# A change to a kernel

A Trainium2 kernel in raw Bass. Each change is traced through the code before it is run; then its result is given, and at the end why.

## The kernel

This version passes the check below. Parts that the changes do not touch are left out, as marked.

~~~python
import concourse.bass as bass
from concourse import mybir
from contextlib import ExitStack, contextmanager
F32 = mybir.dt.float32
F32R = mybir.dt.float32r
U8 = mybir.dt.uint8
ALU = mybir.AluOpType
ACT = mybir.ActivationFunctionType
AX = mybir.AxisListType
class Chain:
    def __init__(self, eng, sem):
        self.eng, self.sem, self.base, self.n = eng, sem, 1, 0
    def link(self, ins):
        self.n += 1
        ins.then_inc(self.sem, 1)
        self.eng.wait_ge(self.sem, self.base + self.n)
# ... lines 17 to 24 left out
class RoutingAhead:
    def __init__(self, nc, name, ctx, x_shape, router_t, bias, logits):
        B, M, D = x_shape
        P = 128
        KD, E = D // P, router_t.shape[1]
# ... lines 30 to 37 left out
    def load(self, eng):
        E = self.experts
# ... lines 40 to 42 left out
def perceiver_attention(nc, ctx_rows, ctx_cols, x_in, keep_mask, ln_cols, wq, wkv, wout,
                        ln_o_g, ln_o_b, gate, x_out, ahead):
    B, M, D = x_in.shape
    N = ctx_rows.shape[1]
    P = 128
    HD = 64
    INNER = wq.shape[1]
    PAIRS = INNER // P
    HALF = INNER // 2
    KD = D // P
    KEYS = N + M
    CT = (N + P - 1) // P
    FULL, REST = N // CT, N % CT
# ... lines 56 to 67 left out
    HB = B // 2
# ... lines 69 to 72 left out
    SCALE = HD ** -0.5
    QP = PAIRS // 2
    HM = HB * M
    with ExitStack() as ctx:
        def sb(name, shape, dt=F32, where=ctx):
            return where.enter_context(nc.sbuf_tensor("a_" + name, shape, dt))
        def ps(name, shape):
# ... lines 80 to 87 stand in the diff
        wv_hi = sb("wv_hi", [P, KD, INNER], F32R)
        wv_lo = sb("wv_lo", [P, KD, INNER], F32R)
        wout_sb = sb("wout_sb", [P, PAIRS, D])
        rows = sb("rows", [P, CT, D])
        kvin_hi = [sb("kvin_hi0", [P, KD, KEYS], F32R)]
        with ExitStack() as early:
            kvin_raw = [sb("kvin_raw0", [P, KD, KEYS], where=early)]
        kvin_lo = [sb("kvin_lo0", [P, KD, KEYS], F32R)]
        with ExitStack() as early:
            qs_hi = sb("qs_hi", [P, HB, PAIRS, M], F32R, where=early)
            qs_lo = sb("qs_lo", [P, HB, PAIRS, M], F32R, where=early)
        kvin_hi.append(sb("kvin_hi1", [P, KD, KEYS], F32R))
        with ExitStack() as early:
            kvin_raw.append(sb("kvin_raw1", [P, KD, KEYS], where=early))
# ... lines 102 to 115 stand in the diff
        mask_u8 = sb("mask_u8", [P, N], U8)
        mask_add = sb("mask_add", [P, KEYS])
        res = sb("res", [P, D])
        xn_t = sb("xn_t", [P, KD, M])
# ... lines 120 to 143 left out
        norm_dram = nc.dram_tensor("a_norm_dram", [B, N, 2], F32, kind="Internal").ap()
        spread_norm = rows[:, :, :].rearrange("p t d -> p (t d)")[:, 0:2 * N].rearrange("p (n s) -> p n s", s=2)
# ... lines 146 to 149 left out
        cols_loaded = sem("cols_loaded")
        o_gain_loaded = sem("o_gain_loaded")
        stage = [wout_sb[:, :, :].rearrange("p k n -> p (k n)")[:, INNER * n:INNER * n + INNER] for n in range(KD)]
        w_loaded = [sem(f"w_loaded{n}") for n in range(2 * KD)]
# ... lines 154 to 159 stand in the diff
        res_loaded = sem("res_loaded")
        res_done = sem("res_done")
        o_gain_done = sem("o_gain_done")
        x_stored = sem("x_stored")
        const_done = sem("const_done")
# ... lines 165 to 171 left out
        norm_loaded = sem("norm_loaded")
        ctx_loaded = sem("ctx_loaded")
        scaled_done = sem("scaled_done")
# ... lines 175 to 183 left out
        lt_hi_done = sem("lt_hi_done")
        lt_lo_done = sem("lt_lo_done")
        lt_stored = sem("lt_stored")
        lt_loaded = sem("lt_loaded")
# ... lines 188 to 194 stand in the diff
        vt_loaded = sem("vt_loaded")
        k_ready = sem("k_ready")
        k_hi_done = sem("k_hi_done")
        kv_free = [sem(f"kv_free{n}") for n in range(2)]
# ... lines 199 to 209 left out
        x_done = sem("x_done")
        xn_done = sem("xn_done")
        xt_ready = sem("xt_ready")
        routed = sem("routed")
# ... lines 214 to 219 stand in the diff
        GAINED = [[], [], [0], [1], [2, 3], [], [], []]
        SPLIT = [[], [], [], [0], [1], [2, 3], [], []]
        def extras(i, hp):
            own = OWN if i else FIRST_OWN
# ... lines 224 to 231 left out
        def turned(i, hp):
            return [j for j, at in ((i - 2, 1), (i - 1 if i == B - 1 else -1, 7)) if j >= 0 and hp == at]
        def led(i, hp):
            return [j for j, at in ((i - 2, 4),) if j >= 0 and hp == at]
# ... lines 236 to 249 left out
        for part in range(2):
            take(kv_use, ("k", 0, part))
        for i in range(B):
            for hp in range(PAIRS):
# ... lines 254 to 262 left out
                if n + 1 < PAIRS * B:
                    for part in range(2):
                        take(kv_use, ("k", n + 1, part))
# ... lines 266 to 285 left out
        def q_bank(u):
            ring = Q_RING[u]
            if ring in ("t", "o"):
                return t_ps if ring == "t" else o_ps
            n = int(ring[-1])
            return kv_ps[:, n, :] if ring[0] == "k" else l_bank(n)
# ... lines 292 to 300 left out
        def _(sp):
            def load_rows(b):
                sp.dma_start(rows[0:FULL, :, :], ctx_rows[b, 0:FULL * CT, :].rearrange("(t p) d -> p t d", p=FULL)).then_inc(rows_loaded, 16)
                sp.dma_start(rows[FULL:RP, 0:REST, :], ctx_rows[b, FULL * CT:N, :].rearrange("(p t) d -> p t d", t=REST)).then_inc(rows_loaded, 16)
            def load_context(b):
                sp.dma_start(kvin_raw[b % 2][:, :, 0:N], ctx_cols[b]).then_inc(ctx_loaded, 16)
            def store_norm(b):
                sp.wait_ge(norm_ready, b + 1)
                sp.dma_start(norm_dram[b, 0:FULL * CT, :].rearrange("(t p) s -> p t s", p=FULL), mean_var[0:FULL, 0:CT, :]).then_inc(norm_stored, 16)
                sp.dma_start(norm_dram[b, FULL * CT:N, :].rearrange("(p t) s -> p t s", t=REST), mean_var[FULL:RP, 0:REST, :]).then_inc(norm_stored, 16)
            def load_norm(b):
                sp.wait_ge(norm_stored, 32 * (b + 1))
                sp.dma_start(spread_norm, norm_dram[b:b + 1, 0:N, :].to_broadcast([P, N, 2])).then_inc(norm_loaded, 16)
            def load_mask(b):
                sp.dma_start(mask_u8[0:M, :], keep_mask[b, :].rearrange("(a n) -> a n", a=1).to_broadcast([M, N])).then_inc(mask_loaded, 16)
            def load_latents(b):
                if b == 0:
                    for dst, src in ((kvin_hi, lt_hi), (kvin_lo, lt_lo)):
                        sp.dma_start(dst[0][:, :, N:KEYS].bitcast(F32), src[:, :, 0:M].bitcast(F32)).then_inc(lt_loaded, 16)
                    return
                for dst, src in ((kvin_hi, lt_dram_hi), (kvin_lo, lt_dram_lo)):
                    for first, end, at in ((0, M, N),) if b % 2 == 0 else ((0, HD, KEYS - HD), (HD, M, N)):
                        sp.dma_start(dst[b % 2][:, :, at:at + end - first].bitcast(F32), src[:, :, M * b + first:M * b + end].rearrange("k p m -> p k m")).then_inc(lt_loaded, 16)
            def load_queries(b):
                sp.dma_start(q_hi[:, :, :].bitcast(F32), q_dram_hi[b]).then_inc(q_loaded, 16)
                sp.dma_start(q_lo[:, :, :].bitcast(F32), q_dram_lo[b]).then_inc(q_loaded, 16)
# ... lines 327 to 335 stand in the diff
            for h in range(2):
                for p in PARTS:
                    sp.dma_start(lat[p, HB * h:HB * h + HB, :], x_in[HB * h:HB * h + HB, p, :].rearrange("b p d -> p b d")).then_inc(l_loaded[h], 16)
            sp.dma_start(cols[:, :, :], ln_cols).then_inc(cols_loaded, 16)
            sp.dma_start(wq_sb[:, :, :], wq.rearrange("(k p) n -> p k n", p=P)).then_inc(wq_loaded, 16)
# ... lines 341 to 347 left out
            load_norm(0)
            for t, src in ((gain_o, ln_o_g), (bias_o, ln_o_b)):
                sp.dma_start(t[:, :], src.rearrange("(a n) -> a n", a=1).to_broadcast([P, D])).then_inc(o_gain_loaded, 16)
            sp.dma_start(tanh_g[:, :], gate.to_broadcast([P, 1])).then_inc(o_gain_loaded, 16)
# ... lines 352 to 372 stand in the diff
            wait_read(sp, *(("tail", u) for u in range(TAILS)))
            sp.dma_start(vt_dram.rearrange("u p d -> p u d"), wout_sb[:, :, :]).then_inc(vt_stored, 16)
            sp.wait_ge(vt_stored, 16)
            sp.dma_start(wout_sb[:, :, :], wout.rearrange("(k p) n -> p k n", p=P)).then_inc(wout_loaded, 16)
            sp.wait_ge(zero_v, 1)
            for b in range(B):
# ... lines 379 to 399 left out
                if b + 2 < B:
                    sp.wait_ge(scaled_done, KD * (b + 2))
# ... lines 402 to 412 left out
        def _(pool):
            pool.sem_inc(pool_chain, 1)
            own = Chain(pool, pool_chain)
            nc.gpsimd.memset(ident[:, :], 0.0).then_inc(const_done, 1)
            nc.gpsimd.memset(eps[:, :], EPS).then_inc(const_done, 1)
            pool.wait_ge(const_done, 1)
# ... lines 419 to 434 stand in the diff
            pool.wait_ge(o_gain_done, 2)
            def add_bias(b):
                pool.wait_ge(res_loaded, 16 * (b + 1))
                nc.gpsimd.tensor_tensor(res[0:M, :], res[0:M, :], bias_o[0:M, :], ALU.add).then_inc(res_done, 1)
            for b in range(B):
                if b + 1 < B:
                    scale(b + 1)
                add_bias(b)
        @block.scalar
        def _(act):
            act.wait_ge(const_done, 2)
            nc.scalar.activation(warm[:, :], eps[:, :], ACT.Sqrt, bias=eps[:, :])
            dev = [0]
            def deviations(first, end):
                dev[0] += 1
                act.wait_ge(var_done, dev[0])
                nc.scalar.activation(std[:, first:end], mean_var[:, first:end, 1], ACT.Sqrt, bias=eps[:, :]).then_inc(std_done, 1)
            def prepare(p, k):
                act.wait_ge(in_done, KD * p + k + 1)
                nc.scalar.activation(kvin_hi[p % 2][:, k, 0:N], kvin_raw[p % 2][:, k, 0:N], ACT.Copy).then_inc(in_hi_done, 1)
# ... lines 455 to 462 stand in the diff
                half, t = divmod(v, END)
                n = KROWS[t]
                act.wait_ge(v_ready, TAILS + VS * i + v + 1)
                if v == 0 and i == 0:
# ... lines 467 to 469 left out
                nc.scalar.activation(v_sb[0:n, half, t, :], kv_bank("v", i, v)[0:n, 0:HALF], ACT.Copy).then_inc(kv_sem("v", i, v), 1)
            def tail_values(u):
                act.wait_ge(v_ready, u + 1)
                nc.scalar.activation(wout_sb[:, u, :], kv_bank("tail", u), ACT.Copy).then_inc(kv_sem("tail", u), 1)
            def keys(n, part):
                c, w = PART[part]
                act.wait_ge(k_ready, 2 * n + part + 1)
                if n:
                    act.wait_ge(s_ready, 2 * n)
                nc.scalar.activation(k_hi[:, c:c + w], kv_bank("k", n, part)[:, 0:w], ACT.Copy).then_inc(k_hi_done, 1)
            def move_t(n, x):
# ... lines 481 to 484 left out
                nc.scalar.activation(probs_t[:, x, M * a:M * b], turned_bank(x, 0), ACT.Copy).then_inc(ta_done, 1)
            def move_next(b):
# ... lines 487 to 489 left out
                nc.scalar.activation(xn_t[:, :, :], turn_bank(b).rearrange("p (k q) -> p k q", q=P)[:, :, 0:M], ACT.Copy).then_inc(turn_sem(b), 1)
            def exponent(n, x):
                act.wait_ge(max_done, 2 * n + x + 1)
                nc.scalar.activation(probs[0:M, x, 0:KEYS], probs[0:M, x, 0:KEYS], ACT.Exp, scale=-1.0,
                                     bias=neg_max[0:M, x:x + 1], accum_out=row_sum[0:M, x:x + 1]).then_inc(exp_done, 1)
            def weights(n):
                act.wait_ge(w_loaded[n], 16)
                if n >= KD:
                    act.wait_ge(q_ready, 2 * PAIRS)
                nc.scalar.activation((wk_hi, wv_hi)[n // KD][:, n % KD, :], stage[n % KD], ACT.Copy).then_inc(w_hi_done, 1)
            def high_latents(h):
                for k in range(KD):
                    act.wait_ge(lat_t_done, KD * h + k + 1)
                    nc.scalar.activation(lt_hi[:, k, HM * h:HM * h + HM], lat_t[:, k, HM * h:HM * h + HM], ACT.Copy).then_inc(lt_hi_done, 1)
            def latent_deviations(h):
                b = slice(HB * h, HB * h + HB)
                for step in range(2):
                    act.wait_ge(l_var_done, 2 * h + step + 1)
                    nc.scalar.activation(l_std[0:M, b], l_mean_var[0:M, b, 1] if step == 0 else l_var[0:M, b], ACT.Sqrt, bias=eps[0:M, :]).then_inc(l_std_done, 1)
            def turned_latents(h):
                for k in range(KD):
                    u = KD * h + k
# ... lines 512 to 540 stand in the diff
            keys(0, 0)
            keys(0, 1)
            weights(2 * KD - 1)
            act.wait_ge(o_gain_loaded, 48)
            nc.scalar.activation(tanh_g[:, :], tanh_g[:, :], ACT.Tanh).then_inc(tanh_done, 1)
            for i in range(B):
                for hp in range(PAIRS):
# ... lines 548 to 560 left out
                    if i + 1 < B:
                        for k in SPLIT[hp]:
                            prepare(i + 1, k)
# ... lines 564 to 572 left out
                    for kind, *at in extras(i, hp):
                        {"v": values, "tail": tail_values}[kind](*at)
# ... lines 575 to 585 left out
        def _(pe):
            def three(out, hi_l, lo_l, hi_r, lo_r, first, last):
                nc.tensor.matmul(out, hi_l, hi_r, start=first, stop=False)
                nc.tensor.matmul(out, hi_l, lo_r, start=False, stop=False)
                return nc.tensor.matmul(out, lo_l, hi_r, start=False, stop=last)
# ... lines 591 to 596 left out
            def queries(u):
                h, m = divmod(u, PAIRS)
                pe.wait_ge(lat_t_done, KD * (h + 1))
                pe.wait_ge(wq_loaded, 16)
                if Q_RING[u][0] == "s":
# ... lines 602 to 609 stand in the diff
                n = KROWS[t]
                if half == 0:
                    pe.wait_ge(in_lo_done, KD * (i + 1))
                    if t >= CT - 1:
# ... lines 614 to 616 left out
                r = slice(KFROM[t], KFROM[t] + n)
                c = slice(HALF * half, HALF * half + HALF)
                for k in range(KD):
                    ins = three(out, kvin_hi[i % 2][:, k, r], kvin_lo[i % 2][:, k, r], wv_hi[:, k, c], wv_lo[:, k, c], k == 0, k == KD - 1)
                ins.then_inc(v_ready, 1)
            def tail_values(u):
                pair, half = divmod(u, 2)
                both = slice(M * (2 * pair + 1) - HD, M * (2 * pair + 1) + HD)
                wait_kv("tail", u)
                c = slice(HALF * half, HALF * half + HALF)
                for k in range(KD):
                    ins = three(kv_bank("tail", u), lt_hi[:, k, both], lt_lo[:, k, both], wv_hi[:, k, c], wv_lo[:, k, c], k == 0, k == KD - 1)
                ins.then_inc(v_ready, 1)
            def keys(n, part, ks):
                i, hp = divmod(n, PAIRS)
                c, w = PART[part]
                m = slice(P * hp, P * hp + P)
                if ks[0] == 0:
                    if hp == 0:
                        pe.wait_ge(in_lo_done, KD * (i + 1))
                        if part:
                            pe.wait_ge(lt_loaded, 32 * (i + 1) + 32 * ((i + 1) // 2))
                    if n == 0:
                        pe.wait_ge(q_lo_done, 2 * PAIRS - 1 + part)
                    wait_kv("k", n, part)
                for k in ks:
                    ins = three(kv_bank("k", n, part)[:, 0:w], wk_hi[:, k, m], wk_lo[:, k, m], kvin_hi[i % 2][:, k, c:c + w], kvin_lo[i % 2][:, k, c:c + w],
# ... lines 644 to 646 left out
            def scores(n):
# ... lines 648 to 653 left out
                for c, w in PART:
                    for step, (q, k) in enumerate(((q_hi, k_hi), (q_hi, k_lo), (q_lo, k_hi))):
# ... lines 656 to 660 left out
            def transposes(n, x):
                pe.wait_ge(p_done, 2 * n + x + 1)
                for r in range(2):
# ... lines 664 to 668 left out
                    for t in range(a, b):
                        ins = nc.tensor.transpose(turned_bank(x, r)[:, M * (t - a):M * (t - a) + M], probs[0:M, x, KFROM[t]:KFROM[t] + P], ident[0:M, 0:M])
                    ins.then_inc(t_ready, 1)
            def attend(n):
                i, hp = divmod(n, PAIRS)
                half = hp // QP
                pe.wait_ge(ta_done, 2 * n + 2)
                pe.wait_ge(tb_done, 2 * n + 2)
                if hp % QP == 0:
# ... lines 678 to 680 left out
                for t in range(KT):
                    for x in range(2):
                        c = HD * (2 * (hp % QP) + x)
# ... lines 684 to 725 left out
            def turn_latents(h):
                pe.wait_ge(l_norm_done, HB * (h + 1))
# ... lines 728 to 734 left out
            pe.wait_ge(const_done, 3)
# ... lines 736 to 784 left out
        def _(dve):
            dve.sem_inc(chain, 1)
# ... lines 787 to 807 left out
            def gained(p, k):
                dve.wait_ge(scaled_done, KD * p + k + 1)
                x = kvin_raw[p % 2][:, k, 0:N]
                nc.vector.tensor_scalar(x, x, cols[:, 0, k:k + 1], cols[:, 1, k:k + 1], ALU.mult, ALU.add).then_inc(in_done, 1)
            def prepare(p, k):
                dve.wait_ge(in_hi_done, KD * p + k + 1)
                nc.vector.tensor_tensor(kvin_lo[p % 2][:, k, 0:N], kvin_raw[p % 2][:, k, 0:N], kvin_hi[p % 2][:, k, 0:N].bitcast(F32), ALU.subtract).then_inc(in_lo_done, 1)
            def mask(i):
                dve.wait_ge(mask_loaded, 16 * (i + 1))
                nc.vector.tensor_scalar(mask_add[0:M, 0:N], mask_u8[0:M, :], 1.0, FAR, ALU.subtract, ALU.mult).then_inc(mask_done, 1)
                dve.wait_ge(mask_done, i + 1)
            def queries(u):
                dve.wait_ge(q_hi_done, u + 1)
                src = q_bank(u)[:, 0:HM].rearrange("p (b q) -> p b q", q=M)
                m = u % PAIRS
                nc.vector.scalar_tensor_tensor(qs_lo[:, :, m, :], src, SCALE, qs_hi[:, :, m, :].bitcast(F32), ALU.mult, ALU.subtract).then_inc(q_lo_done, 1)
            def keys(n, part):
                c, w = PART[part]
                dve.wait_ge(k_hi_done, 2 * n + part + 1)
                nc.vector.tensor_tensor(k_lo[:, c:c + w], kv_bank("k", n, part)[:, 0:w], k_hi[:, c:c + w].bitcast(F32),
                                        ALU.subtract).then_inc(kv_sem("k", n, part), 1)
            def maximum(n, x):
# ... lines 830 to 832 left out
                nc.vector.tensor_tensor_reduce(out=probs[0:M, x, 0:KEYS], in0=s_ps[0:M, x, 0:KEYS], in1=mask_add[0:M, :], scale=-1.0,
                                               scalar=3.0e38, op0=ALU.add, op1=ALU.min, accum_out=neg_max[0:M, x:x + 1]).then_inc(max_done, 1)
            def divide(n, x):
                dve.wait_ge(exp_done, 2 * n + x + 1)
                own.link(nc.vector.reciprocal(row_inv[0:M, x:x + 1], row_sum[0:M, x:x + 1]))
                nc.vector.tensor_scalar(probs[0:M, x, 0:KEYS], probs[0:M, x, 0:KEYS], row_inv[0:M, x:x + 1], None, ALU.mult).then_inc(p_done, 1)
# ... lines 839 to 863 left out
            def finish(i):
                y = y_bank(i) if i == B - 1 else tail
                own.link(nc.vector.scalar_tensor_tensor(tail[0:M, :], y[0:M, :], mean_var[0:M, OUT, 0:1], gain_o[0:M, :], ALU.subtract, ALU.mult))
                if i == B - 1:
                    dve.sem_inc(kv_sem("y", i), 1)
                dve.wait_ge(res_done, i + 1)
                nc.vector.scalar_tensor_tensor(tail[0:M, :], tail[0:M, :], rstd[0:M, OUT:OUT + 1], res[0:M, :], ALU.mult, ALU.add).then_inc(x_done, 1)
# ... lines 871 to 876 left out
            def normalise_next(b):
                if b < B - 1:
                    dve.wait_ge(x_stored, 16 * b + 16)
                nc.vector.tensor_scalar(normal_of(b), tail[0:M, :], mean_var[0:M, NEXT_IN, 0:1], rstd[0:M, NEXT_IN:NEXT_IN + 1],
                                        ALU.subtract, ALU.mult).then_inc(xn_done, 1)
# ... lines 882 to 886 left out
            def weights(n):
                dve.wait_ge(w_hi_done, n + 1)
                hi, lo = ((wk_hi, wk_lo), (wv_hi, wv_lo))[n // KD]
                nc.vector.tensor_tensor(lo[:, n % KD, :], stage[n % KD], hi[:, n % KD, :].bitcast(F32), ALU.subtract).then_inc(w_lo_done, 1)
            def low_latents(h):
                for k in range(KD):
                    dve.wait_ge(lt_hi_done, KD * h + k + 1)
                    at = (slice(0, P), k, slice(HM * h, HM * h + HM))
                    nc.vector.tensor_tensor(lt_lo[at], lat_t[at], lt_hi[at].bitcast(F32), ALU.subtract).then_inc(lt_lo_done, 1)
            def latents(h):
                b = slice(HB * h, HB * h + HB)
                dve.wait_ge(l_loaded[h], 32)
                for j in range(HB * h, HB * h + HB):
                    ins = nc.vector.bn_stats(l_stats[0:M, j, :], lat[0:M, j, :])
                own.link(ins)
                for j in range(HB * h, HB * h + HB):
# ... lines 903 to 906 left out
                own.link(nc.vector.tensor_tensor(l_var[0:M, b], l_mean_var[0:M, b, 1], l_rstd[0:M, b], ALU.mult))
                nc.vector.tensor_tensor(l_var[0:M, b], l_var[0:M, b], l_rstd[0:M, b], ALU.mult).then_inc(l_var_done, 1)
                dve.wait_ge(l_std_done, 2 * h + 2)
                own.link(nc.vector.reciprocal(l_std[0:M, b], l_std[0:M, b]))
                own.link(nc.vector.tensor_tensor(l_rstd[0:M, b], l_rstd[0:M, b], l_std[0:M, b], ALU.mult))
# ... lines 912 to 942 stand in the diff
            keys(0, 0)
            keys(0, 1)
            weights(2 * KD - 1)
            dve.wait_ge(const_done, 6)
            def gain_output():
                dve.wait_ge(tanh_done, 1)
                dve.wait_ge(o_gain_loaded, 48)
                for t in (gain_o, bias_o):
                    nc.vector.tensor_scalar(t[:, :], t[:, :], tanh_g[:, 0:1], None, ALU.mult).then_inc(o_gain_done, 1)
            for i in range(B):
                for hp in range(PAIRS):
# ... lines 954 to 993 left out
                    if i + 1 < B:
                        for k in SPLIT[hp]:
                            prepare(i + 1, k)
                        for k in GAINED[hp]:
                            gained(i + 1, k)
# ... lines 999 to 1016 left out
def three(nc, out, left_hi, left_lo, right_hi, right_lo, start, stop):
    nc.tensor.matmul(out, left_hi, right_hi, start=start, stop=False)
    nc.tensor.matmul(out, left_hi, right_lo, start=False, stop=False)
    return nc.tensor.matmul(out, left_lo, right_hi, start=False, stop=stop)
# ... lines 1021 to 1027 left out
class ExpertTensors:
    def __init__(self, nc, name, ctx, B, tokens, D, E, core, last):
        P = 128
        KD, FG = D // P, HIDDEN // E
        def sb(n, shape, dt=F32, where=ctx):
            return where.enter_context(nc.sbuf_tensor(f"{name}_{n}", shape, dt))
# ... lines 1034 to 1049 left out
def gated_experts(nc, name, x_in, routing, pieces, gate, gates, y_pairs, x_out, core, tensors=None, ahead=None, handed=None):
    B, M, D = x_in.shape
    P = 128
    T = B * M
    PAD = B // 2
    KD = D // P
    E = routing.experts
# ... lines 1057 to 1075 left out
    with ExitStack() as ctx:
        def sb(n, shape, dt=F32, where=ctx):
            return where.enter_context(nc.sbuf_tensor(f"{name}_{n}", shape, dt))
        def sem(n):
            return nc.alloc_semaphore(f"{name}_{n}")
# ... lines 1081 to 1101 left out
        HEIGHT = [min(P, T - P * t) for t in range(TILES)]
# ... lines 1103 to 1117 left out
        before, starts_of = (cut(E, E) for _ in range(2))
# ... lines 1119 to 1129 left out
        count, start, end = cut(E), cut(E), cut(E)
# ... lines 1131 to 1133 left out
        H, HT_T, Y = 0, 2, 4
# ... lines 1135 to 1144 left out
        const_done = sem("const_done")
# ... lines 1146 to 1218 left out
        def _(sp):
# ... lines 1220 to 1298 left out
            for t in range(TILES):
                sp.wait_ge(x_done[t], 1)
                row, end = P * t, P * t + HEIGHT[t]
# ... lines 1302 to 1310 left out
        def _(pool):
            for q in range(2):
                pool.sem_inc(wlo_pool[q], LOW0)
            nc.gpsimd.memset(before, 1.0).then_inc(const_done, 1)
            nc.gpsimd.memset(earlier, 1.0).then_inc(const_done, 1)
            nc.gpsimd.memset(ones, 1.0).then_inc(const_done, 1)
            pool.wait_ge(const_done, 3)
            nc.gpsimd.affine_select(out=before, in_=before, compare_op=ALU.is_gt, fill=0.0, base=0,
                                    pattern=[[1, E], [-1, E]], channel_multiplier=0).then_inc(const_done, 1)
            nc.gpsimd.affine_select(out=earlier, in_=earlier, compare_op=ALU.is_gt, fill=0.0, base=0,
                                    pattern=[[1, P]], channel_multiplier=-1).then_inc(const_done, 1)
            for n in range(4):
                nc.gpsimd.memset(sums[n][:, 0:PAD, :], 0.0).then_inc(const_done, 1)
            nc.gpsimd.memset(table[:, :], 0.0).then_inc(const_done, 1)
            nc.gpsimd.memset(ident[:, :], 0.0).then_inc(const_done, 1)
            pool.wait_ge(const_done, 11)
            nc.gpsimd.affine_select(out=ident[:, :], in_=ident[:, :], compare_op=ALU.not_equal, fill=1.0, base=0,
                                    pattern=[[-1, P]], channel_multiplier=1).then_inc(const_done, 1)
            def low_weights(q, first, end):
                for n in range(first, end):
                    g, c = divmod(n, PIECES)
                    if not by_dve(g, c):
                        pool.wait_ge(whi_done[q], n + 1)
                        nc.gpsimd.tensor_tensor(split_dst(wab_lo, wy_lo, c), raw_of(q, n),
                                                split_dst(wab_hi, wy_hi, c).bitcast(F32), ALU.subtract).then_inc(wlo_pool[q], 1)
# ... lines 1336 to 1360 left out
            if handed is not None:
                pool.sem_inc(handed.tail_done, 1)
# ... lines 1363 to 1368 left out
        def _(act):
            def split(q, g, c):
                n = PIECES * g + c
                wait_raw(act, q, n)
                nc.scalar.activation(split_dst(wab_hi, wy_hi, c), raw_of(q, n), ACT.Copy).then_inc(whi_done[q], 1)
# ... lines 1374 to 1377 left out
            def move_tokens(q, s):
                act.wait_ge(st_ready[q], s + 1)
                nc.scalar.activation(x_hi[:, s, :, :], token_bank(s).rearrange("p (k q) -> p k q", q=P), ACT.Copy).then_inc(xhi_done[q], 1)
            def high_hidden(q, g, s):
                act.wait_ge(t_ready[q], SIZE[q] * g + s + 1)
                nc.scalar.activation(ht_hi[:, s, :, :], banks[:, HT_T + s % 2, 0:FG].rearrange("p (f t) -> p f t", t=P),
                                     ACT.Copy).then_inc(hi_done[q], 1)
# ... lines 1385 to 1406 left out
            act.wait_ge(const_done, 11)
# ... lines 1408 to 1428 left out
            for t in HELPED:
                n = HEIGHT[t]
                act.wait_ge(y_loaded[t], 16)
                nc.scalar.activation(y_got[0:n, t, 1, :], y_got[0:n, t, 1, :], ACT.Copy, scale=by_tile[0:n, t, 1:2]).then_inc(y_scaled, 1)
        @block.tensor
        def _(pe):
            pe.wait_ge(const_done, 5)
# ... lines 1436 to 1454 left out
            pe.wait_ge(const_done, 12)
# ... lines 1456 to 1544 left out
        def _(dve):
            dve.sem_inc(chain, 1)
            for q in range(2):
                dve.sem_inc(h_done[q], H0)
                dve.sem_inc(lo_done[q], LO0)
                dve.sem_inc(add_done[q], ADD0)
                dve.sem_inc(wlo_dve[q], LOW0)
            own = Chain(dve, chain)
            dve.wait_ge(const_done, 4)
# ... lines 1554 to 1563 left out
            nc.vector.tensor_tensor(p_exp[0:M, :, :], logits[0:M, :, :], l_max[0:M, :].unsqueeze(2).to_broadcast([M, B, E]), ALU.subtract).then_inc(shift_done, 1)
# ... lines 1565 to 1574 left out
            dve.wait_ge(const_done, 9)
# ... lines 1576 to 1614 left out
            def split(q, g, c):
                n = PIECES * g + c
                dve.wait_ge(whi_done[q], n + 1)
                nc.vector.tensor_tensor(split_dst(wab_lo, wy_lo, c), raw_of(q, n), split_dst(wab_hi, wy_hi, c).bitcast(F32),
                                        ALU.subtract).then_inc(wlo_dve[q], 1)
# ... lines 1620 to 1626 left out
            nc.vector.tensor_copy(expert[:, SLOTS:SLOTS + 1], end[0:1, E - 1:E]).then_inc(expert_done, 1)
            def low_tokens(q, s):
                dve.wait_ge(xhi_done[q], s + 1)
                nc.vector.tensor_tensor(x_lo[:, s, :, :], token_bank(s).rearrange("p (k q) -> p k q", q=P),
                                        x_hi[:, s, :, :].bitcast(F32), ALU.subtract).then_inc(xlo_done[q], 1)
            def low_hidden(q, g, s):
                dve.wait_ge(hi_done[q], SIZE[q] * g + s + 1)
                nc.vector.tensor_tensor(ht_lo[:, s, :, :], banks[:, HT_T + s % 2, 0:FG].rearrange("p (f t) -> p f t", t=P),
                                        ht_hi[:, s, :, :].bitcast(F32), ALU.subtract).then_inc(lo_done[q], 1)
# ... lines 1636 to 1643 left out
            def group(q, g, turning):
                size = SIZE[q]
                for s in range(size):
                    n = size * g + s
                    dve.wait_ge(s_done[q], n + 1)
                    nc.vector.tensor_tensor(h_sb[:, s % 2, :], h_sb[:, s % 2, :], banks[:, H + s % 2, FG:2 * FG], ALU.mult).then_inc(h_done[q], 1)
# ... lines 1650 to 1678 left out
            dve.sem_inc(gates_done, 1)
# ... lines 1680 to 1704 left out
class ContextAhead:
    def __init__(self, nc, ctx, over, batches, tokens, ctx_pieces, wk_t, wv_t):
        self.ctx_pieces, self.wk_t, self.wv_t = ctx_pieces, wk_t, wv_t
        KD, P, self.width = ctx_pieces.shape[1:]
        W = wk_t.shape[2]
        PIECE = KD * self.width
        def sb(n, shape, dt=F32, where=ctx):
            return where.enter_context(nc.sbuf_tensor("ahead_" + n, shape, dt))
# ... lines 1713 to 1746 left out
    def load_part(self, eng, c, part):
        KD = self.ctx_pieces.shape[1]
        n = KD // self.PARTS[c]
        to = self.flat[c][:, n * self.width * part:n * self.width * (part + 1)] if c < 3 else self.last[part]
        eng.dma_start(to.rearrange("p (k n) -> p k n", n=self.width),
                      self.ctx_pieces[c, n * part:n * part + n].rearrange("k p n -> p k n")).then_inc(self.piece_loaded[c], 16)
    def load_piece(self, eng, c):
        for part in range(self.PARTS[c]):
            self.load_part(eng, c, part)
class SumsAhead:
    RING = 4
    def __init__(self, nc, ctx, ahead, rows_at, x_in, y_pairs, core):
        B, M, D = x_in.shape
        P = 128
        self.core, self.x_in, self.y_pairs, self.M = core, x_in, y_pairs, M
        self.y_got = ctx.enter_context(nc.sbuf_tensor("sums_y_got", [P, self.RING, TOP, D], F32))
        self.x_mid, self.rows_at = ahead.x_mid, rows_at
        ahead.last.append(ctx.enter_context(nc.sbuf_tensor("sums_piece3_end", [P, B * D], F32))[:, 0:ahead.last[0].shape[1]])
# ... lines 1765 to 1776 left out
        M = self.M
# ... lines 1778 to 1781 left out
def strided_attention(nc, x_in, y_pairs, gates, ahead, sums, wq_t, bias_qkv, wo_t, bo, gate, x_out, routing):
    B, M, D = x_in.shape
    P = 128
    H = 16
    HD = D // H
    KD = D // P
    QH = P // HD
    HH = H // 2
    T = B * M
    HT = T // 2
    HB = B // 2
    BJ = ahead.width // QH
    J = BJ // B
# ... lines 1795 to 1797 left out
    SCALE = HD ** -0.5
    with ExitStack() as ctx:
        def sb(n, shape, dt=F32, where=ctx):
            return where.enter_context(nc.sbuf_tensor("g_" + n, shape, dt))
        def sem(n):
            return nc.alloc_semaphore("g_" + n)
# ... lines 1804 to 1810 left out
        wq_lo, wq_hi = (sb(n, [P, KD, D], F32R) for n in ("wq_lo", "wq_hi"))
# ... lines 1812 to 1830 left out
        probs = ahead.flat[2][:, KD * T:KD * T + 2 * H * J].rearrange("p (u n) -> p u n", u=2)
# ... lines 1832 to 1841 left out
        wq_loaded = sem("wq_loaded")
        wo_loaded = sem("wo_loaded")
        const_done = sem("const_done")
# ... lines 1845 to 1853 left out
        wq_hi_done = sem("wq_hi_done")
        wq_lo_done = sem("wq_lo_done")
# ... lines 1856 to 1863 left out
        q_ready = sem("q_ready")
# ... lines 1865 to 1885 left out
        EQUAL = ((0, 1), (2, 3), (4, 5, 6, 7))
# ... lines 1887 to 1903 left out
        def _(sp):
# ... lines 1905 to 1909 left out
            sp.dma_start(wq_raw[:, :, :], wq_t).then_inc(wq_loaded, 16)
# ... lines 1911 to 1918 left out
            def store_normal(group):
                for b in group:
                    sp.wait_ge(next_norm, b + 1)
                    sp.dma_start(routing.xn_dram[M * b:M * b + M, :], x_next[b // HB][0:M, b % HB, :]).then_inc(routing.stored, 16)
# ... lines 1923 to 1933 left out
        def _(pool):
            nc.gpsimd.memset(ident[:, :], 0.0).then_inc(const_done, 1)
            nc.gpsimd.memset(eps[:, :], EPS).then_inc(const_done, 1)
            pool.wait_ge(const_done, 2)
            nc.gpsimd.affine_select(out=ident[:, :], in_=ident[:, :], compare_op=ALU.not_equal, fill=1.0, base=0,
                                    pattern=[[-1, P]], channel_multiplier=1).then_inc(const_done, 1)
# ... lines 1940 to 1945 left out
        def _(act):
            act.wait_ge(bias_loaded, 16)
            nc.scalar.activation(q_bias[:, :], bias[:, 0, :], ACT.Copy, scale=SCALE).then_inc(q_bias_done, 1)
# ... lines 1949 to 1962 left out
            def move_tokens(b):
                act.wait_ge(xt_ready, b + 1)
                nc.scalar.activation(xn_hi[:, :, M * b:M * b + M], fill_bank("x", b).rearrange("p (k q) -> p k q", q=P)[:, :, 0:M],
                                     ACT.Copy).then_inc(xhi_done, 1)
            def move_queries(n):
                h, m = divmod(n, KD)
                act.wait_ge(q_ready, n + 1)
                nc.scalar.activation(q_t[h][m], fill_bank("q", n)[:, 0:HT], ACT.Identity, bias=q_bias[:, m:m + 1],
                                     scale=SCALE).then_inc(fill_free("q", n), 1)
# ... lines 1972 to 1974 left out
            act.wait_ge(const_done, 2)
# ... lines 1976 to 1979 left out
            act.wait_ge(wq_loaded, 16)
            for k in range(KD):
                nc.scalar.activation(wq_hi[:, k, :], wq_raw[:, k, :], ACT.Copy).then_inc(wq_hi_done, 1)
# ... lines 1983 to 1992 left out
            def high_output_weights(k):
                if k == 0:
                    act.wait_ge(wo_loaded, 16)
                nc.scalar.activation(wo_hi[:, k, :], wo_raw[:, k, :], ACT.Copy).then_inc(wo_hi_done, 1)
# ... lines 1997 to 2006 left out
            def element(b):
# ... lines 2008 to 2010 left out
                nc.scalar.activation(v_nat[0:J, b, :], banks[0:J, VN + b % 4, :], ACT.Copy).then_inc(vn_done, 1)
            def exponent(n):
                act.wait_ge(sub_done, n + 1)
                nc.scalar.activation(probs[0:M, n % 2, :], probs[0:M, n % 2, :], ACT.Exp).then_inc(exp_done, 1)
            def move_t(n, r):
# ... lines 2016 to 2018 left out
                nc.scalar.activation(probs_t[n % 2][0:J, 4 * M * r:4 * M * r + 4 * M], banks[0:J, TP + r % 2, 0:4 * M], ACT.Copy).then_inc(t_done, 1)
# ... lines 2020 to 2023 left out
            def move_next(b):
                act.wait_ge(next_turned, b + 1)
                nc.scalar.activation(next_t[b], banks[:, b % 3, :].rearrange("p (k q) -> p k q", q=P)[:, :, 0:M], ACT.Copy).then_inc(next_moved, 1)
# ... lines 2027 to 2032 left out
            for n in range(B):
# ... lines 2034 to 2038 left out
                nc.scalar.activation(xn_hi[:, :, M * n:M * n + M], banks[:, O, 0:KD * M].rearrange("p (k q) -> p k q", q=M),
                                     ACT.Copy).then_inc(ohi_done, 1)
# ... lines 2041 to 2052 left out
        def _(pe):
# ... lines 2054 to 2073 left out
            def queries(n):
                h, m = divmod(n, KD)
                wait_bank("q", n)
                t = slice(HT * h, HT * h + HT)
                c = slice(P * m, P * m + P)
                for k in range(KD):
                    ins = three(nc, fill_bank("q", n)[:, 0:HT], wq_hi[:, k, c], wq_lo[:, k, c], xn_hi[:, k, t], xn_lo[:, k, t] if h else first_lo[:, k, :],
                                k == 0, k == KD - 1)
                ins.then_inc(q_ready, 1)
# ... lines 2083 to 2105 left out
            def scores(n):
                if n >= 2:
                    pe.wait_ge(sub_done, n - 1)
                for c in range(KD):
                    at = QH * J * (c % 2)
# ... lines 2111 to 2146 left out
            def route_next(b):
# ... lines 2148 to 2150 left out
                E = routing.experts
# ... lines 2152 to 2184 left out
        def _(dve):
# ... lines 2186 to 2200 left out
            def normalise(g):
                at = slice(EQUAL[g][0], EQUAL[g][-1] + 1)
# ... lines 2203 to 2267 left out
            def next_normal(g):
                group = GROUPS[g]
                at = slice(group[0], group[-1] + 1)
# ... lines 2271 to 2304 left out
def flamingo_layers(nc, x, ctx_1024, a_ctx_t, mask_BxS2_bk0, g_xattn, g_ffn,
# ... lines 2306 to 2309 left out
    B, M, D = x.shape
    P = 128
# ... lines 2312 to 2342 left out
def weight_pieces(np, w_a, w_b, w_y):
    E, D, F = w_a.shape
    P = 128
    KD, FG = D // P, HIDDEN // E
# ... lines 2347 to 2351 left out
def context_pieces(np, rows, heads, together):
    B, N, D = rows.shape
    P = 128
    J, C = N // heads, heads // together
# ... lines 2356 to 2384 left out
~~~

## The check

Each version is built for the chip and then run in the instruction-level simulator with its race detector on. The run must end, and the outputs must be finite and agree with the reference within bounds. A version can fail by a data race, a semaphore race, a deadlock, NaN or inf, wrong values, a read of memory that it has not written, or a refusal by the build. The simulator fills memory that was never written with NaN and refuses most reads of bytes that still belong to an earlier tile.

## Change 1, to the kernel above

~~~diff
--- before.py
+++ after.py
@@ -80,8 +80,12 @@
             return ctx.enter_context(nc.psum_tensor("a_" + name, shape, F32))
         def sem(name):
             return nc.alloc_semaphore("a_" + name)
+        with ExitStack() as early:
+            lat = sb("lat", [P, B, D], where=early)
         wk_hi = sb("wk_hi", [P, KD, INNER], F32R)
         wk_lo = sb("wk_lo", [P, KD, INNER], F32R)
+        with ExitStack() as early:
+            wq_lo = sb("wq_lo", [P, KD, INNER], F32R, where=early)
         with ExitStack() as early:
             wq_sb = sb("wq_sb", [P, KD, INNER], where=early)
             lat_t = sb("lat_t", [P, KD, B * M], where=early)
@@ -102,14 +106,13 @@
         kvin_lo.append(sb("kvin_lo1", [P, KD, KEYS], F32R))
         k_hi = sb("k_hi", [P, KEYS], F32R)
         k_lo = sb("k_lo", [P, KEYS], F32R)
-        with ExitStack() as early:
-            lat = sb("lat", [P, B, D], where=early)
+        q_hi = sb("q_hi", [P, PAIRS, M], F32R)
+        q_lo = sb("q_lo", [P, PAIRS, M], F32R)
         with ExitStack() as early:
             lt_hi = sb("lt_hi", [P, KD, B * M], F32R, where=early)
             lt_lo = sb("lt_lo", [P, KD, B * M], F32R, where=early)
+            wq_hi = sb("wq_hi", [P, KD, INNER], F32R, where=early)
         v_sb = sb("v_sb", [P, 2, KT, HALF])
-        q_hi = sb("q_hi", [P, PAIRS, M], F32R)
-        q_lo = sb("q_lo", [P, PAIRS, M], F32R)
         probs = sb("probs", [P, 2, KT * P])
         probs_t = sb("probs_t", [P, 2, KT * M])
         out_t = sb("out_t", [P, PAIRS, M])
@@ -154,6 +157,9 @@
         w_hi_done = sem("w_hi_done")
         w_lo_done = sem("w_lo_done")
         wq_loaded = sem("wq_loaded")
+        wq_hi_done = sem("wq_hi_done")
+        wq_lo_done = sem("wq_lo_done")
+        first_scaled = sem("first_scaled")
         wout_loaded = sem("wout_loaded")
         rows_loaded = sem("rows_loaded")
         mask_loaded = sem("mask_loaded")
@@ -188,7 +194,7 @@
         q_ready = sem("q_ready")
         q_hi_done = sem("q_hi_done")
         q_lo_done = sem("q_lo_done")
-        q_stored = sem("q_stored")
+        q_stored = [sem(f"q_stored{part}") for part in range(2)]
         q_loaded = sem("q_loaded")
         v_ready = sem("v_ready")
         vt_stored = sem("vt_stored")
@@ -214,6 +220,9 @@
         chain = sem("chain")
         pool_chain = sem("pool_chain")
         halves = (slice(0, HD), slice(HD, P))
+        WHOLE = 4
+        QW_ORDER = [*range(WHOLE, PAIRS), *range(WHOLE)]
+        POOL_SCALES = 3
         OWN = [2, 1, 1, 1, 1, 2, 0, 0]
         FIRST_OWN = [4, 3, 2, 1, 1, 1, 0, 0]
         NEXT = [0, 0, 0, 0, 0, 0, 2, 2]
@@ -327,9 +336,10 @@
             def load_weights(n):
                 k, half = n % KD, n // KD
                 sp.dma_start(stage[k], wkv[P * k:P * k + P, INNER * half:INNER * half + INNER]).then_inc(w_loaded[n], 16)
-            def store_queries(h):
+            def store_queries(h, part):
+                m = slice(QP * part, QP * part + QP)
                 for dst, src in ((q_dram_hi, qs_hi), (q_dram_lo, qs_lo)):
-                    sp.dma_start(dst[HB * h:HB * h + HB].rearrange("b p h m -> p b h m"), src[:, :, :, :].bitcast(F32)).then_inc(q_stored, 16)
+                    sp.dma_start(dst[HB * h:HB * h + HB, :, m, :].rearrange("b p h m -> p b h m"), src[:, :, m, :].bitcast(F32)).then_inc(q_stored[part], 16)
             def store_normal(b):
                 sp.wait_ge(xn_done, b + 1)
                 sp.dma_start(ahead.xn_dram[M * b:M * b + M, :], normal_of(b)).then_inc(ahead.stored, 16)
@@ -352,21 +362,27 @@
             ahead.load(sp)
             sp.wait_ge(lt_lo_done, KD)
             load_latents(0)
+            sp.wait_ge(q_lo_done, QP)
+            store_queries(0, 0)
             for n in range(KD, 2 * KD):
                 sp.wait_ge(w_lo_done, n - KD + 1)
                 load_weights(n)
-            sp.wait_ge(q_lo_done, PAIRS)
-            store_queries(0)
+                if n == 2 * KD - 2:
+                    sp.wait_ge(q_lo_done, PAIRS)
+                    store_queries(0, 1)
             sp.wait_ge(scaled_done, KD)
             load_rows(1)
-            sp.wait_ge(q_stored, 32)
+            for part in range(2):
+                sp.wait_ge(q_stored[part], 32)
             load_queries(0)
             sp.wait_ge(lt_lo_done, 2 * KD)
             for dst, src in ((lt_dram_hi, lt_hi), (lt_dram_lo, lt_lo)):
                 sp.dma_start(dst.rearrange("k p m -> p k m"), src[:, :, :].bitcast(F32)).then_inc(lt_stored, 16)
-            sp.wait_ge(q_lo_done, 2 * PAIRS)
-            store_queries(1)
-            sp.wait_ge(q_stored, 64)
+            for part in range(2):
+                sp.wait_ge(q_lo_done, PAIRS + QP * part + QP)
+                store_queries(1, part)
+            for part in range(2):
+                sp.wait_ge(q_stored[part], 64)
             sp.wait_ge(lt_stored, 32)
             load_latents(1)
             load_context(1)
@@ -419,16 +435,19 @@
             nc.gpsimd.affine_select(out=ident[:, :], in_=ident[:, :], compare_op=ALU.not_equal, fill=1.0, base=0,
                                     pattern=[[-1, P]], channel_multiplier=1).then_inc(const_done, 1)
             nc.gpsimd.memset(mean_var[:, :, :], 1.0).then_inc(const_done, 1)
-            nc.gpsimd.memset(probs[:, :, :], 0.0).then_inc(const_done, 1)
             nc.gpsimd.memset(mask_add[:, :], 0.0).then_inc(const_done, 1)
-            def scale(p):
+            def scale(p, end=KD):
                 pool.wait_ge(ctx_loaded, 16 * (p + 1))
                 pool.wait_ge(norm_loaded, 16 * (p + 1))
-                for k in range(KD):
+                for k in range(end):
                     x = kvin_raw[p % 2][:, k, 0:N]
                     own.link(nc.gpsimd.tensor_tensor(x, x, spread_norm[:, :, 0], ALU.subtract))
                     nc.gpsimd.tensor_tensor(x, x, spread_norm[:, :, 1], ALU.mult).then_inc(scaled_done, 1)
-            scale(0)
+            scale(0, POOL_SCALES)
+            pool.wait_ge(first_scaled, KD - POOL_SCALES)
+            pool.sem_inc(scaled_done, KD - POOL_SCALES)
+            pool.wait_ge(q_ready, 2 * PAIRS)
+            nc.gpsimd.memset(probs[:, :, :], 0.0).then_inc(const_done, 1)
             pool.wait_ge(lt_stored, 32)
             pool.wait_ge(v_ready, TAILS)
             nc.gpsimd.memset(v_sb[:, :, END - 1:KT, :], 0.0).then_inc(zero_v, 1)
@@ -455,8 +474,8 @@
             def queries(u):
                 h, m = divmod(u, PAIRS)
                 act.wait_ge(q_ready, u + 1)
-                if u == PAIRS:
-                    act.wait_ge(q_stored, 32)
+                if u >= PAIRS and m % QP == 0:
+                    act.wait_ge(q_stored[m // QP], 32)
                 nc.scalar.activation(qs_hi[:, :, m, :], q_bank(u)[:, 0:HM].rearrange("p (b q) -> p b q", q=M), ACT.Copy,
                                      scale=SCALE).then_inc(q_hi_done, 1)
             def values(i, v):
@@ -512,29 +531,44 @@
                     act.wait_ge(l_tr_done, u + 1)
                     nc.scalar.activation(lat_t[:, k, HM * h:HM * h + HM], l_bank(u)[:, 0:HM], ACT.Identity, scale=cols[:, 2, k:k + 1],
                                          bias=cols[:, 3, k:k + 1]).then_inc(lat_t_done, 1)
+            def query_weights(m):
+                c = slice(P * m, P * m + P)
+                act.wait_ge(wq_loaded, 16)
+                nc.scalar.activation(wq_hi[:, :, c], wq_sb[:, :, c], ACT.Copy).then_inc(wq_hi_done, 1)
             latent_deviations(0)
             act.wait_ge(cols_loaded, 16)
             turned_latents(0)
             latent_deviations(1)
+            high_latents(0)
+            for m in range(WHOLE, PAIRS):
+                query_weights(m)
             queries(0)
             queries(1)
             turned_latents(1)
             deviations(0, CT)
-            high_latents(0)
             queries(2)
+            high_latents(1)
+            queries(3)
+            for m in range(WHOLE):
+                query_weights(m)
+            queries(4)
             weights(0)
-            queries(3)
+            queries(5)
             weights(1)
-            high_latents(1)
-            queries(4)
+            queries(6)
             weights(2)
-            queries(5)
+            queries(7)
             weights(3)
-            queries(6)
-            queries(7)
-            for k in range(KD):
-                prepare(0, k)
-            for u in range(PAIRS, 2 * PAIRS):
+            queries(8)
+            prepare(0, 0)
+            queries(9)
+            queries(10)
+            prepare(0, 1)
+            queries(11)
+            queries(12)
+            prepare(0, 2)
+            prepare(0, 3)
+            for u in range(13, 2 * PAIRS):
                 queries(u)
             for n in range(KD, 2 * KD - 1):
                 weights(n)
@@ -602,8 +636,15 @@
                     pe.wait_ge(lat_t_done, 2 * KD)
                 if q_before(u) is not None:
                     pe.wait_ge(q_lo_done, q_before(u) + 1)
+                c, at = slice(P * m, P * m + P), slice(HM * h, HM * h + HM)
+                if u >= WHOLE:
+                    pe.wait_ge(lt_lo_done, KD * (h + 1))
+                    pe.wait_ge(wq_lo_done, QW_ORDER.index(m) + 1)
                 for k in range(KD):
-                    ins = nc.tensor.matmul(q_bank(u)[:, 0:HM], wq_sb[:, k, P * m:P * m + P], lat_t[:, k, HM * h:HM * h + HM], start=(k == 0), stop=(k == KD - 1))
+                    if u < WHOLE:
+                        ins = nc.tensor.matmul(q_bank(u)[:, 0:HM], wq_sb[:, k, c], lat_t[:, k, at], start=(k == 0), stop=(k == KD - 1))
+                    else:
+                        ins = three(q_bank(u)[:, 0:HM], wq_hi[:, k, c], wq_lo[:, k, c], lt_hi[:, k, at], lt_lo[:, k, at], k == 0, k == KD - 1)
                 ins.then_inc(q_ready, 1)
             def values(i, v):
                 half, t = divmod(v, END)
@@ -912,31 +953,59 @@
                 for j in range(HB * h, HB * h + HB):
                     nc.vector.tensor_scalar(lat[0:M, j, :], lat[0:M, j, :], l_mean_var[0:M, j, 0:1], l_rstd[0:M, j:j + 1],
                                             ALU.subtract, ALU.mult).then_inc(l_norm_done, 1)
+            def query_weights(m):
+                c = slice(P * m, P * m + P)
+                dve.wait_ge(wq_hi_done, QW_ORDER.index(m) + 1)
+                if m < WHOLE:
+                    dve.wait_ge(q_ready, m + 1)
+                nc.vector.tensor_tensor(wq_lo[:, :, c], wq_sb[:, :, c], wq_hi[:, :, c].bitcast(F32), ALU.subtract).then_inc(wq_lo_done, 1)
+            def scale_first(k):
+                dve.wait_ge(ctx_loaded, 16)
+                dve.wait_ge(norm_loaded, 16)
+                x = kvin_raw[0][:, k, 0:N]
+                own.link(nc.vector.tensor_tensor(x, x, spread_norm[:, :, 0], ALU.subtract))
+                nc.vector.tensor_tensor(x, x, spread_norm[:, :, 1], ALU.mult).then_inc(first_scaled, 1)
             latents(0)
             latents(1)
+            low_latents(0)
+            for m in range(WHOLE, PAIRS):
+                query_weights(m)
             dve.wait_ge(const_done, 4)
             moments(0, range(CT)).then_inc(var_done, 1)
             queries(0)
             queries(1)
             spread_rows()
-            low_latents(0)
             queries(2)
+            low_latents(1)
+            queries(3)
+            for m in range(WHOLE):
+                query_weights(m)
+            queries(4)
             weights(0)
-            queries(3)
+            queries(5)
             weights(1)
-            low_latents(1)
-            queries(4)
+            queries(6)
             weights(2)
-            queries(5)
+            queries(7)
             weights(3)
-            queries(6)
-            queries(7)
+            for k in range(POOL_SCALES, KD):
+                scale_first(k)
             dve.wait_ge(cols_loaded, 16)
-            for k in range(KD):
-                gained(0, k)
-            for k in range(KD):
-                prepare(0, k)
-            for u in range(PAIRS, 2 * PAIRS):
+            gained(0, 0)
+            queries(8)
+            queries(9)
+            gained(0, 1)
+            queries(10)
+            prepare(0, 0)
+            queries(11)
+            gained(0, 2)
+            prepare(0, 1)
+            queries(12)
+            dve.wait_ge(first_scaled, KD - POOL_SCALES)
+            gained(0, 3)
+            prepare(0, 2)
+            prepare(0, 3)
+            for u in range(13, 2 * PAIRS):
                 queries(u)
             for n in range(KD, 2 * KD - 1):
                 weights(n)
~~~

### Trace

1. Hunks in order.
   - `lat` moves in front of `wk_hi` in a closed scope; `wq_lo` gets a closed scope before that of `wq_sb`.
   - `q_hi`, `q_lo` move ahead of `lt_hi`; `wq_hi` joins the `lt_hi`, `lt_lo` scope, under `v_sb` and what follows it.
   - New semaphores are `wq_hi_done`, `wq_lo_done`, `first_scaled`; `q_stored` becomes two.
   - New constants are `WHOLE = 4`, `QW_ORDER`, `POOL_SCALES = 3`.
   - SP: `store_queries` works by part and is placed earlier.
   - Pool: `scale(0, 3)`, a wait on `first_scaled`, a `sem_inc` of `scaled_done`, and a later `probs` memset.
   - ACT, PE, DVE: split query weights, three-pass queries from u = 4, new interleaving, `scale_first` on DVE.

2. `lat` over `wk_hi`. The printed lists indicate PAIRS = 8, KD = 4, B = 8, hence D = 512 and INNER = 1024. `lat` is 8 x 512 x 4 = 16384 bytes and `wk_hi` is 4 x 1024 x 4 = 16384 bytes. Could `weights(0)` overwrite `lat` while PE still turns it? ACT runs `turned_latents(1)` earlier, and its `act.wait_ge(l_tr_done, u + 1)` reaches 8. Both halves have been transposed before `wk_hi` is written.

3. `wq_lo` and `wq_sb`. The `wq_lo` scope closes before the next one opens, so both can start at one address, making the subtraction in place with equal 4-byte elements. Does any reader still need the raw columns? Columns 4 to 7 feed only the split path. Columns 0 to 3 are read raw by PE for u = 0 to 3, and DVE has `if m < WHOLE: dve.wait_ge(q_ready, m + 1)`. The ACT copy is covered by `wq_hi_done` at `QW_ORDER.index(m) + 1`: m = 4 gives 1, m = 7 gives 4, m = 0 gives 5, m = 3 gives 8. The alias is guarded.

4. PE operands. u = 4 waits `lt_lo_done` 4 and `wq_lo_done` 1; u = 8 (h = 1, m = 0) waits 8 and 5; u = 15 (m = 7) waits 8 and 4. The low parts follow the high parts, so `wq_hi` and `lt_hi` are covered transitively. All four operands are F32R, and HM is still one bank's output. No unwritten operand is found.

5. `wq_hi` under later buffers. `probs` can lie under it, and its memset now waits `q_ready` 16, after the last query matmul. `const_done` counts ident 1, eps 2, select 3, mean_var 4, mask_add 5, probs 6; DVE waits 4 and later 6. `v_sb` zeroing waits `v_ready` at TAILS. Could `mask_add`, still cleared early, also fall inside? The scope ends at 256·M + 16384 bytes, while `mask_add` starts at 5120·KT + 8·KT·M + 32·M + N past the same base. The values of M, N and KT are not printed, so this cannot be closed or confirmed here.

6. Query stores. `store_queries(0, 0)` follows `q_lo_done` 4, and part 1 follows 8. ACT at u = 8 waits `q_stored[0]` 32 and at u = 12 waits `q_stored[1]` 32. Each part has two DMAs of 16 and DVE's `qs_lo` follows `q_hi_done`. For h = 1 the waits are 12 and 16, then both semaphores reach 64. With one semaphore per part, no completion of one part can fill the other's count.

7. Deadlock check. ACT runs q8, prepare 0, q9, q10, prepare 1, q11, q12, prepare 2, prepare 3. DVE runs gained 0, q8, q9, gained 1, q10, prepare 0, q11, gained 2, prepare 1, q12, gained 3. ACT prepare 0 needs `in_done` 1, posted before DVE q8. ACT prepare 1 needs 2, posted after DVE q9, which ACT has already fed. Prepare 2 and 3 need 3 and 4, posted after DVE q12, which ACT feeds before them. SP needs `w_lo_done` 3 and `q_lo_done` 8 for part 1; DVE has both before `queries(8)`. No cycle appears among the printed lines.

8. The split scaling. Pool posts `scaled_done` on the multiplies of k = 0, 1, 2, then:
   `pool.wait_ge(first_scaled, KD - POOL_SCALES)`
   `pool.sem_inc(scaled_done, KD - POOL_SCALES)`
   The amount is 1. What holds the `sem_inc` behind the k = 2 multiply? `own.link` waits only on the subtract, and the multiply has no later wait on Pool. The `first_scaled` wait is met by DVE's k = 3 multiply, which depends on `ctx_loaded` and `norm_loaded` alone; DVE issues it before `gained(0, 0)`, so it may be posted long before Pool reaches k = 2.

9. Who consumes the count? `gained(0, 2)` waits `scaled_done >= 3`. The intended sources are k = 0, 1, 2. With the k = 2 multiply still running, k = 0, k = 1 and the `sem_inc` also make 3. The Trainium skill's PSUM page states that a sequencer instruction waits only for earlier engine instructions to be dispatched, not completed, so an increment of that kind is no completion signal. `gained(0, 2)` then reads and rewrites `kvin_raw[0][:, 2, 0:N]` while Pool may still write it.

10. Does another line close this? DVE's `dve.wait_ge(first_scaled, KD - POOL_SCALES)` stands after `gained(0, 2)` and guards only DVE's own k = 3. Between `gained(0, 1)` and `gained(0, 2)` DVE waits on nothing from Pool's third multiply. Elsewhere, `dve.sem_inc(kv_sem("y", i), 1)` follows an `own.link`, which does wait for completion; here the multiply is unlinked. The full count is sound: reaching 4 needs all four increments, so `load_rows(1)` is safe over `spread_norm`, and `gained(0, 3)` is safe too.

11. Weighing. The in-place `wq_lo`, the `lat` alias, the store counts and the interleaving all close. The `mask_add` placement stays open on omitted sizes. The strongest finding is the wait for 3 on `scaled_done`, which two different sets of increments can meet; the matching data conflict on `kvin_raw[0]` follows from it. Whether the detector takes the Pool `sem_inc` as ordered after the preceding Pool instruction is the remaining doubt. The forecast is a semaphore race.

Verdict before the run: it fails with a semaphore race (chance of passing: 42 in 100).

### Result

The version failed with a semaphore race.

~~~text
SemaphoreRace: DVE (I-9023) waits for semaphore $137 a_scaled_done >= 3, which can be met by Pool (I-320) (incremented it to 3) and also by Pool (I-322) (incremented it to 4): on hardware the wait may pass after either.
~~~

## Trying a fix

Steps 8 and 9 found this fault. In the message, I-320 is the k = 2 multiply, which takes `scaled_done` to 3, and I-322 is the `pool.sem_inc`, which takes it to 4. The waiter I-9023 is `gained(0, 2)`.

~~~diff
--- before.py
+++ after.py
@@ -446,4 +446,5 @@
             scale(0, POOL_SCALES)
             pool.wait_ge(first_scaled, KD - POOL_SCALES)
+            pool.wait_ge(scaled_done, POOL_SCALES)
             pool.sem_inc(scaled_done, KD - POOL_SCALES)
             pool.wait_ge(q_ready, 2 * PAIRS)
~~~

Pool now waits for its three multiplies to complete before adding DVE's share, so the increment to 4 is ordered after every increment that the wait for 3 counts. Counts and sizes stay as they were, and the new wait depends only on earlier Pool work, so it closes no cycle. The remaining risk is a fault that this one hid, such as the early `mask_add` memset falling inside `wq_hi`, which rests on omitted sizes. Chance of passing: 77 in 100.

The patched version passed the check.

The pass confirms that the added wait removes the race; the patched version was not run on a chip. The patch cures the fault and keeps the Pool and DVE split of the scaling. It gives up only a `sem_inc` issued while the third multiply still runs. The forecast's `mask_add` risk rests on omitted sizes: no fault showed there, but the pass does not establish the layout.

## Why change 1 failed

The deciding rule comes from the message: a wait for a count must not be open to either of two increments. An uncounted increment is safe when it is ordered after the wait, or after the increments that the wait counted. The `sem_inc` was ordered after neither.

Before the change, `scale(0)` gave all four counts from Pool's multiplies themselves, and each next multiply stood behind a linked subtract.

A chip could be harmed (not run): `gained(0, 2)` could touch `kvin_raw[0][:, 2, 0:N]` while Pool still writes it.

The trace in hindsight. Steps 8 and 9 decided it: the unlinked third multiply, and a count of 3 that the `sem_inc` can complete.

Step 7 is false in "Prepare 2 and 3 need 3 and 4, posted after DVE q12". Count 3 comes from `gained(0, 2)`, which stands after `queries(11)` and before `queries(12)`; only count 4 follows q12. The absence of a cycle among the printed lines still holds.

Step 8 is false in "depends on `ctx_loaded` and `norm_loaded` alone". The k = 3 multiply also waits for its linked subtract and stands behind `weights(3)` in DVE's order.

Step 5 left `mask_add` open on unprinted sizes. The patched version leaves it unchanged and passes, so it caused no failure in the simulator; the placement itself stays unconfirmed. Step 11's doubt about how the checker orders the `sem_inc` is settled by the message.

To carry over. When part of a counted loop moves to another engine and a bare `sem_inc` supplies the missing counts, check every wait for an intermediate count: the `sem_inc` must be ordered after that wait, or after the completion of the engine instructions whose increments the wait counts. Otherwise the `sem_inc` may meet the wait in place of one of them.
